# Reordering the gate path (normed-row transpose, its PSUM copy and the gate matmuls) against the hidden-layer transposes in the pipelined GNN loop

A Trainium2 kernel in raw Bass, reviewed for correctness before it was run.

## The reference

~~~python
import numpy as np
import jax
import jax.numpy as jnp
def _softmax(x, axis=-1):
    return jax.nn.softmax(x, axis=axis)
def _gelu(x):
    return jax.nn.gelu(x, approximate=True)
def _silu(x):
    return jax.nn.silu(x)
def _sigmoid(x):
    return jax.nn.sigmoid(x)
def _layernorm(x, axis=-1, eps=1e-05):
    m = jnp.mean(x, axis=axis, keepdims=True)
    v = jnp.var(x, axis=axis, keepdims=True)
    return (x - m) / jnp.sqrt(v + eps)
def _scatter_add(tgt, idx, src, axis=0):
    return tgt.at[idx].add(src)
def _segment_sum(src, seg, n):
    return jax.ops.segment_sum(src, seg, n)
kernel_name = 'mk_adj_ffn_d1_adj_r2_1599d5'
def setup_inputs(seed: int=0):
    np.random.seed(seed)
    _w = jnp.asarray
    def _rec_inputs():
        import jax
        import jax.numpy as jnp
        _gk = jax.random.key(seed)
        x = -0.0002928 + 1 * jax.random.normal(jax.random.fold_in(_gk, 1), (8, 1024, 128), jnp.float32)
        _a = jax.random.bernoulli(jax.random.fold_in(_gk, 2), 0.00195312, (8, 1024, 1024))
        _a = jnp.logical_or(_a, jnp.swapaxes(_a, -1, -2))
        _a = jnp.logical_or(_a, jnp.eye(1024, dtype=bool))
        _af = _a.astype(jnp.float32)
        _af = _af * jax.random.uniform(jax.random.fold_in(_gk, 3), (8, 1024, 1024), jnp.float32, 0.05, 1)
        adj = _af
        return (x, adj)
    x, adj = _rec_inputs()
    def _L0_gnn_setup():
        import jax, jax.numpy as jnp
        import numpy as np
        B, N, D, H = (8, 1024, 128, 512)
        RMS_EPS = 1e-06
        def _rmsnorm(h, w, eps=RMS_EPS):
            var = jnp.mean(jnp.square(h), axis=-1, keepdims=True)
            return h * jax.lax.rsqrt(var + eps) * w
        key = jax.random.key(seed)
        ks = jax.random.split(key, 5)
        x = jax.random.normal(ks[0], (B, N, D), dtype=jnp.float32)
        adjacency = jax.random.uniform(ks[1], (B, N, N), dtype=jnp.float32)
        epsilon = jnp.zeros((), dtype=jnp.float32)
        W1 = jax.random.normal(ks[2], (D, H), dtype=jnp.float32) * (1.0 / np.sqrt(D))
        b1 = jnp.zeros((H,), dtype=jnp.float32)
        rms_weight = jnp.ones((H,), dtype=jnp.float32)
        W2 = jax.random.normal(ks[3], (H, D), dtype=jnp.float32) * (1.0 / np.sqrt(H))
        b2 = jnp.zeros((D,), dtype=jnp.float32)
        return {'x': x, 'adjacency': adjacency, 'epsilon': epsilon, 'W1': W1, 'b1': b1, 'rms_weight': rms_weight, 'W2': W2, 'b2': b2}
    _L0_gnn_all = _L0_gnn_setup()
    _L0_gnn_in = {k: v for k, v in _L0_gnn_all.items() if k in ('epsilon', 'W1', 'b1', 'rms_weight', 'W2', 'b2')}
    del _L0_gnn_all
    def _L0_ffn_setup():
        import jax, jax.numpy as jnp
        import numpy as np
        B, S, D, H, E, K = (8, 4096, 128, 512, 8, 2)
        key = jax.random.key(seed)
        ks = jax.random.split(key, 7)
        s_in = 1.0 / np.sqrt(D)
        s_hid = 1.0 / np.sqrt(H)
        return {'x': jax.random.normal(ks[0], (B, S, D), dtype=jnp.float32), 'Wg': jax.random.uniform(ks[1], (E, D), jnp.float32, -s_in, s_in), 'bg': jax.random.uniform(ks[2], (E,), jnp.float32, -s_in, s_in), 'W1': jax.random.uniform(ks[3], (E, H, D), jnp.float32, -s_in, s_in), 'b1': jax.random.uniform(ks[4], (E, H), jnp.float32, -s_in, s_in), 'W2': jax.random.uniform(ks[5], (E, D, H), jnp.float32, -s_hid, s_hid), 'b2': jax.random.uniform(ks[6], (E, D), jnp.float32, -s_hid, s_hid)}
    _L0_ffn_all = _L0_ffn_setup()
    _L0_ffn_in = {k: v for k, v in _L0_ffn_all.items() if k in ('Wg', 'bg', 'W1', 'b1', 'W2', 'b2')}
    del _L0_ffn_all
    return {'x': x, 'adj': adj, 'L0_gnn_epsilon': _L0_gnn_in['epsilon'], 'L0_gnn_W1': _L0_gnn_in['W1'], 'L0_gnn_b1': _L0_gnn_in['b1'], 'L0_gnn_rms_weight': _L0_gnn_in['rms_weight'], 'L0_gnn_W2': _L0_gnn_in['W2'], 'L0_gnn_b2': _L0_gnn_in['b2'], 'L0_ffn_Wg': _L0_ffn_in['Wg'], 'L0_ffn_bg': _L0_ffn_in['bg'], 'L0_ffn_W1': _L0_ffn_in['W1'], 'L0_ffn_b1': _L0_ffn_in['b1'], 'L0_ffn_W2': _L0_ffn_in['W2'], 'L0_ffn_b2': _L0_ffn_in['b2']}
def reference(x, adj, L0_gnn_epsilon, L0_gnn_W1, L0_gnn_b1, L0_gnn_rms_weight, L0_gnn_W2, L0_gnn_b2, L0_ffn_Wg, L0_ffn_bg, L0_ffn_W1, L0_ffn_b1, L0_ffn_W2, L0_ffn_b2):
    import jax
    import jax.numpy as jnp
    def _L0_gnn_ref(x, adjacency, epsilon, W1, b1, rms_weight, W2, b2):
        import jax, jax.numpy as jnp
        import numpy as np
        B, N, D, H = (8, 1024, 128, 512)
        RMS_EPS = 1e-06
        def _rmsnorm(h, w, eps=RMS_EPS):
            var = jnp.mean(jnp.square(h), axis=-1, keepdims=True)
            return h * jax.lax.rsqrt(var + eps) * w
        neighbor_sum = jnp.einsum('bnm,bmd->bnd', adjacency, x)
        agg = epsilon * x + neighbor_sum
        h = jnp.einsum('bnd,dh->bnh', agg, W1) + b1
        h = jax.nn.silu(_rmsnorm(h, rms_weight))
        out = jnp.einsum('bnh,hd->bnd', h, W2) + b2
        return out
    def _L0_ffn_ref(x, Wg, bg, W1, b1, W2, b2):
        import jax, jax.numpy as jnp
        import numpy as np
        B, S, D, H, E, K = (8, 4096, 128, 512, 8, 2)
        gate_scores = jnp.einsum('bsd,ed->bse', x, Wg) + bg
        topk_scores, topk_idx = jax.lax.top_k(gate_scores, K)
        topk_probs = jax.nn.softmax(topk_scores, axis=-1)
        combine = jnp.sum(topk_probs[..., None] * jax.nn.one_hot(topk_idx, E, dtype=x.dtype), axis=-2)
        out = jnp.zeros_like(x)
        for e in range(E):
            h = jax.nn.relu(jnp.einsum('bsd,hd->bsh', x, W1[e]) + b1[e])
            y = jnp.einsum('bsh,dh->bsd', h, W2[e]) + b2[e]
            out = out + combine[..., e:e + 1] * y
        return out
    x = x + _L0_gnn_ref(_layernorm(x, axis=-1), adj, L0_gnn_epsilon, L0_gnn_W1, L0_gnn_b1, L0_gnn_rms_weight, L0_gnn_W2, L0_gnn_b2)
    x = x + _L0_ffn_ref(_layernorm(x, axis=-1), L0_ffn_Wg, L0_ffn_bg, L0_ffn_W1, L0_ffn_b1, L0_ffn_W2, L0_ffn_b2)
    return x
_drawn_inputs = setup_inputs
def setup_inputs(seed=0):
    import zlib
    import numpy as np
    out = dict(_drawn_inputs(seed))
    spreads = {'L0_gnn_b1': (0.0, 0.1), 'L0_gnn_rms_weight': (1.0, 0.2), 'L0_gnn_b2': (0.0, 0.1)}
    factors = {'L0_ffn_b1': 4.563, 'L0_ffn_b2': 3.608}
    for name, (base, spread) in spreads.items():
        noise = np.random.default_rng([zlib.crc32(name.encode()), seed]).standard_normal(out[name].shape)
        drawn = base * np.exp(spread * noise) if base else spread * noise
        out[name] = jnp.asarray(drawn.astype(out[name].dtype))
    for name, factor in factors.items():
        out[name] = (out[name] * factor).astype(out[name].dtype)
    return out
~~~

## The kernel before

This version passed the check below.

Parts that the change does not touch are left out, as marked.

~~~python
from contextlib import ExitStack
import numpy as np
import concourse.bass as bass
from concourse import mybir
FP32 = mybir.dt.float32
FP32R = mybir.dt.float32r
BF16 = mybir.dt.bfloat16
I32 = mybir.dt.int32
ALU = mybir.AluOpType
ACT = mybir.ActivationFunctionType
AX = mybir.AxisListType
P = 128
TILE = 256
def build(nc, x, adj, eps, W1, b1, rms_w, W2, b2, Wg, bg, F1, fb1, F2, fb2, out):
    B, N, D = x.shape
    H = W1.shape[1]
    E = Wg.shape[0]
    TOK = B * N
    NT = TOK // P
    TPB = N // P
    GT = 4
    GTOK = GT * P
    NG = NT // GT
    GPB = TPB // GT
    assert GPB == 2
    HC = H // P
    J = TILE // P
    NTILE = (2 * TOK + E * (TILE - 1)) // TILE
    MAXT = -(-TOK // TILE)
    R = TOK + TILE
    SPARE = NTILE - -(-2 * TOK // TILE)
    ID, GAP = D, D + 1
    ROW = D + 2
    CB1, CB2 = 0, HC
    BROW = CB2 + D
    WROW = 2 * H + BROW
    BIG = 3.0e38
    NOWHERE = 2 * TOK + TILE
    EARLY = 2 * GTOK * (NG - 2) // E // TILE
    assert EARLY * TILE * E <= 2 * GTOK * (NG - 2) and EARLY >= 4
    CH = 8
    NTX = -(-NTILE // 4) * 4
    NQ = NTX // 4
    RPT = 16 * J
    MIN_LOW = -(-(2 * TOK - TOK) // TILE)
    MIN_REAL = -(-2 * TOK // TILE)
    NCH = NT // CH
    slots = nc.dram_tensor("slots", [E * R + SPARE * TILE, ROW], FP32, kind="Internal").ap()
    parts = nc.dram_tensor("parts", [2 * TOK, D], FP32, kind="Internal").ap()
    ctx = ExitStack()
    with ctx:
        def sb(name, shape, dt=FP32):
            return ctx.enter_context(nc.sbuf_tensor(name, shape, dt))
        def sem(name):
            return ctx.enter_context(nc.semaphore(name))
# ... lines 56 to 82 left out
        NS = HC + E * HC + E
# ... lines 84 to 170 left out
        def bank(name):
            return ctx.enter_context(nc.psum_tensor(name, [P, 512], FP32))
        ps_t = [bank(f"ps_t{i}") for i in range(2)]
        ps_agg = [bank(f"ps_agg{i}") for i in range(2)]
        ps_h = [bank(f"ps_h{i}") for i in range(2)]
        ps_y = bank("ps_y")
        ps_g = bank("ps_g")
        h_last = (ps_h[0], ps_h[1], ps_agg[0], ps_agg[1])
        def w_bank(e, i):
            return (ps_t, (ps_y, ps_g))[e][i] if e < 2 else (ps_agg, ps_h, ps_t)[(e - 2) % 3][i]
        def hT_bank(par, c):
            return (ps_y, ps_agg[1 - par], ps_h[0], ps_h[1])[c]
        s_x0 = sem("x0_in")
        s_xr = sem("x_rest_in")
# ... lines 185 to 268 left out
        BY_DVE, BY_PE = (0, 1, 2, 4, 5, 6), (3, 7)
        FIRST_HALF = NCH // 2
# ... lines 271 to 377 left out
                wait(sp, s_reluD, 2 * (t - 3))
                wait(sp, s_yb, t - 3)
                sp.dma_start(wcur[k].bitcast(FP32),
                             expert_w[:, bass.ds(expert, 1), :].rearrange("p o w -> p (o w)").bitcast(FP32)
                             ).then_inc(s_W1cur[k], 16)
            sp.wait_ge(s_early, 1)
            early_row = sp.value_load(early_table[0:1, 1:2], min_val=0, max_val=(E - 1) * R)
            early_expert = sp.value_load(early_table[0:1, 0:1], min_val=0, max_val=E - 1)
            for t in range(4):
                load_rows(t, t, of_table(t)[0])
            sp.wait_ge(s_wTa, 2 * E)
            sp.wait_ge(s_wTd, E)
            sp.wait_ge(s_fb1c, 1)
            sp.wait_ge(s_fb2, 16)
            for t in range(4):
                load_weights(t, t, of_table(t)[1])
            sp.wait_ge(s_tail, 1)
            fill_tails(sp, range(0, E // 2))
            def landed_counts(i, least):
                return [sp.value_load(landed[0:1, i, k:k + 1], min_val=RPT * ((least + 3 - k) // 4), max_val=RPT * NQ)
                        for k in range(4)]
            def results_landed(counts_):
                for k in range(4):
                    sp.wait_ge(s_ysc[k], counts_[k])
            def load_high(chunks):
                for n in chunks:
                    sp.dma_start(high_part_in[n], parts_t[:, 1, n * CH:(n + 1) * CH, :]).then_inc(s_high[n], 16)
            counts = []
            def load(t, k):
                if t == NTILE - 1:
                    sp.wait_ge(s_landed, 1)
                    counts.append(landed_counts(0, MIN_LOW))
                if t == EARLY:
                    sp.wait_ge(s_table, 1)
                if t >= 4:
                    rows_, expert = of_table(t)
                    load_rows(t, k, rows_)
                    load_weights(t, k, expert)
            second_part(sp, load, 0)
            results_landed(counts[0])
            for n in range(NCH):
                sp.dma_start(low_part_in[n], parts_t[:, 0, n * CH:(n + 1) * CH, :]).then_inc(s_low[n], 16)
            of_half = landed_counts(2, MIN_LOW)
            for k in range(4):
                sp.wait_ge(s_W1cur[k], 16 * ((NTILE + 3 - k) // 4))
            results_landed(of_half)
            load_high(range(FIRST_HALF))
            of_all = landed_counts(1, MIN_REAL)
            results_landed(of_all)
            load_high(range(FIRST_HALF, NCH))
            for n in range(NCH):
                if n in BY_PE:
                    sp.wait_ge(s_sumA, 2 * BY_PE.index(n) + 2)
                else:
                    sp.wait_ge(s_sum, BY_DVE.index(n) + 1)
                sp.dma_start(out_t[:, n], x_all[:, n * CH:(n + 1) * CH, :]).then_inc(s_stored, 16)
            for k in range(4):
                sp.wait_ge(s_ysc[k], added((NTILE + 3 - k) // 4))
            sp.wait_ge(s_stored, 16 * NCH)
        @block.tensor
        def _(pe):
            pe.wait_ge(s_ident, 1)
            def three_passes(out_, w_hi, w_lo, m_hi, m_lo, start, stop):
                pe.matmul(out_, w_hi, m_hi, start=start, stop=False)
                pe.matmul(out_, w_hi, m_lo, start=False, stop=False)
                return pe.matmul(out_, w_lo, m_hi, start=False, stop=stop)
            def transpose_rows(buf, m):
                for j in range(GT):
                    ins = pe.transpose(ps_t[m % 2][:, j * P:(j + 1) * P],
                                       adj_in[buf][:, j, m::TPB], ident[:, :])
                ins.then_inc(s_tp, 1)
            def first_layer(q, tiles, banks):
                for j in tiles:
                    if j < 2:
                        wait(pe, s_silu, 4 * q - 1 + j)
                    elif len(banks) == 2:
                        pe.wait_ge(s_hb, 4 * q + j - 1)
                    js = slice(j * P, (j + 1) * P)
                    three_passes(banks[j % len(banks)][:, :], aggT_hi[:, js], aggT_lo[:, js], W1_hi[:, :], W1_lo[:, :],
                                 start=True, stop=True).then_inc(s_h, 1)
            def transpose_hidden(q, chunks):
                for c in chunks:
                    for j in range(GT):
                        ins = pe.transpose(hT_bank((q + 1) % 2, c)[:, j * P:(j + 1) * P],
                                           hn[:, j, c * P:(c + 1) * P], ident[:, :])
                    ins.then_inc(s_hT, 1)
            def transpose_normed(q, bank_):
                pe.wait_ge(s_row1, q + 1)
                for j in range(GT):
                    ins = pe.transpose(bank_[:, j * P:(j + 1) * P], rows[q % 2][:, 0, j, 0:D], ident[:, :])
                ins.then_inc(s_xT, 1)
            def gate(q):
                pe.wait_ge(s_xTc, q + 1)
                if isinstance(q, int) and q == 0:
                    pe.wait_ge(s_smallc, 1)
                wait(pe, s_base, q)
                for j in range(GT):
                    ins = pe.matmul(ps_g[:, j * E:(j + 1) * E], xn2T[:, j * P:(j + 1) * P], WgT,
                                    start=True, stop=True)
                ins.then_inc(s_gate, 1)
            def rank(q):
                pe.wait_ge(s_both, q + 1)
                pe.matmul(ps_g[:, 0:(GT + 1) * E], earlier[:, :],
                          both[:, :, :].rearrange("p t e -> p (t e)"), start=True, stop=False)
                for j in range(GT):
                    n = GT - j
                    ins = pe.matmul(ps_g[:, (j + 1) * E:(GT + 1) * E].rearrange("p (n e) -> p n e", e=E),
                                    ones[:, :], both[:, j:j + 1, :].broadcast_to([P, n, E]),
                                    start=False, stop=(j == GT - 1))
                ins.then_inc(s_rank, 1)
            def second_layer(q, chunks):
                wait(pe, s_x1, q)
                for c in chunks:
                    pe.wait_ge(s_silu, 4 * q + c + 1)
                    for j in range(GT):
                        ins = pe.matmul(ps_y[:, j * P:(j + 1) * P], siluT[:, c, j * P:(j + 1) * P], W2s[:, c, :],
                                        start=(c == 0 and j == 0), stop=(c == HC - 1 and j == GT - 1))
                if HC - 1 in chunks:
                    ins.then_inc(s_y, 1)
            def keep_busy(bank_, n):
                for i in range(n):
                    pe.transpose(bank_[:, 0:P], ident[:, :], ident[:, :])
            def expert_weights(e):
                if e == 0:
                    pe.wait_ge(s_F1, 16)
                    pe.wait_ge(s_F2, 16)
                    pe.wait_ge(s_lo, TPB * NG)
                wait(pe, s_wTd, e - 2)
                for c in range(HC):
                    ins = pe.transpose(w_bank(e, 0)[:, c * P:(c + 1) * P], F1raw[:, e * HC + c, :], ident[:, :])
                ins.then_inc(s_wT, 1)
                wait(pe, s_wTa, 2 * (e - 2))
                for c in range(HC):
                    ins = pe.transpose(w_bank(e, 1)[:, c * P:(c + 1) * P], F2raw[:, e, c * P:(c + 1) * P], ident[:, :])
                ins.then_inc(s_wT, 1)
            pe.wait_ge(s_epsadd, 4)
            transpose_rows(0, 0)
            transpose_rows(0, 1)
            def step(g, par, b):
                def M(m):
                    if has(g, 0):
                        if par == 0 and m % (TPB // 2) == 0:
                            pe.wait_ge(s_xl, b * 2 + m // (TPB // 2) + 1)
                        pe.wait_ge(s_lo, TPB * g + m + 1)
                        ins = three_passes(ps_agg[par][:, :], xn_hi[:, m, :], xn_lo[:, m, :],
                                           adjT_hi[m % 2][:, :], adjT_lo[m % 2][:, :],
                                           start=(m == 0), stop=(m == TPB - 1))
                        ins.then_inc(s_mm, 1)
                        if m + 2 < TPB:
                            transpose_rows(par, m + 2)
                        elif has(g, -1):
                            if m + 2 == TPB:
                                pe.wait_ge(s_epsadd, 4 * g + 8)
                            transpose_rows(1 - par, m + 2 - TPB)
                if has(g, 1):
                    pe.wait_ge(s_agg, g)
                    if isinstance(g, int) and g == 1:
                        pe.wait_ge(s_W1l, 1)
                    first_layer(g - 1, (0, 1), ps_h)
                M(0)
                if has(g, 1):
                    first_layer(g - 1, (2, 3), ps_h)
                M(1)
                M(2)
                M(3)
                if has(g, 2):
                    q = g - 2
                    transpose_normed(q, ps_y)
                M(4)
                if has(g, 2):
                    q = g - 2
                    gate(q)
                M(5)
                if has(g, 1):
                    pe.wait_ge(s_hn, g)
                    pe.wait_ge(s_hna, g)
                    transpose_hidden(g - 1, (0, 1, 2, 3))
                M(6)
                M(7)
                if has(g, 2):
                    q = g - 2
                    rank(q)
                if has(g, 1):
                    q = g - 1
                    second_layer(q, range(HC))
                if isinstance(g, int) and g == 0:
                    pe.wait_ge(s_const, 16 * 9)
                    pe.transpose(ps_g[:, 0:NS], small[:, :], ident[0:NS, 0:NS]).then_inc(s_smallT, 1)
            first_part(pe, step, NG - 1)
            q = NG - 1
            pe.wait_ge(s_agg, NG)
            first_layer(q, range(GT), h_last)
            expert_weights(0)
            pe.wait_ge(s_x1, NG - 1)
            pe.wait_ge(s_base, NG - 2)
            expert_weights(1)
            pe.wait_ge(s_hb, 4 * q + 1)
            keep_busy(ps_h[0], 20)
            pe.wait_ge(s_hn, NG)
            pe.wait_ge(s_hna, NG)
            pe.wait_ge(s_wTd, 2)
            pe.wait_ge(s_wTa, 4)
            transpose_hidden(q, (0, 1))
            transpose_normed(q - 1, ps_t[0])
            transpose_hidden(q, (2, 3))
            second_layer(q, (0,))
            gate(q - 1)
            pe.wait_ge(s_silu, 4 * q + 2)
            expert_weights(2)
            second_layer(q, (1, 2, 3))
            rank(q - 1)
            for e in range(3, 7):
                expert_weights(e)
            transpose_normed(q, ps_y)
            expert_weights(7)
            gate(q)
            pe.wait_ge(s_wTd, E)
            pe.wait_ge(s_wTa, 2 * E)
            keep_busy(ps_y, 12)
            ps_e = [ps_t[0], ps_t[1]]
            ps_1 = [ps_agg[0], ps_h[0], ps_h[1], ps_agg[1]]
            ps_2 = [ps_y, ps_g]
            def expert_of(t):
                if t < EARLY:
                    return early_expert
                n = t - EARLY
                return pe.value_load(table[n:n + 1, 0:1], min_val=0, max_val=E - 1)
            def of(w, expert):
                return w[:, bass.ds(expert, 1), :].rearrange("p o w -> p (o w)")
            pe.wait_ge(s_early, 1)
            early_expert = pe.value_load(early_table[0:1, 0:1], min_val=0, max_val=E - 1)
            pe.wait_ge(s_wTa, 2 * (E - 1))
            pe.wait_ge(s_wTd, E - 1)
            def tile(t, k):
                if t == 1:
                    rank(NG - 1)
                if t == 3:
                    pe.wait_ge(s_base, NG)
                if t == EARLY + 2:
                    pe.wait_ge(s_table, 1)
                if live(t, 0):
                    pe.wait_ge(s_slot[k], 16 * (t // 4 + 1) if isinstance(t, int) else t * 4 + (16 - 4 * k))
                    wait(pe, s_eTc, t - 1)
                    for j in range(J):
                        ins = pe.transpose(ps_e[k % 2][:, j * P:(j + 1) * P], slot[t % 8][:, j, 0:D], ident[:, :])
                    ins.then_inc(s_eT, 1)
                if live(t, 1):
                    u, ku = t - 1, (k - 1) % 4
                    pe.wait_ge(s_eTc, u + 1)
                    pe.wait_ge(s_W1cur[ku],
                               16 * (u // 4 + 1) if isinstance(u, int) else u * 4 + (16 - 4 * ku))
                    for c in range(HC):
                        wait(pe, s_reluD if c % 2 else s_reluA, 2 * (u - 1) + c // 2 + 1)
                        cs = slice(c * P, (c + 1) * P)
                        three_passes(ps_1[c][:, 0:TILE], W1cur[ku][:, 0, cs], W1cur[ku][:, 1, cs],
                                     xeT_hi[ku % 2], xeT_lo[ku % 2], start=True, stop=True).then_inc(s_l1, 1)
                if live(t, 2):
                    u, ku = t - 2, (k - 2) % 4
                    pe.wait_ge(s_reluA, 2 * u + 2)
                    pe.wait_ge(s_reluD, 2 * u + 2)
                    wait(pe, s_yb, u - 1)
                    expert = expert_of(u)
                    for j in range(J):
                        for c in range(HC):
                            ins = pe.matmul(ps_2[ku % 2][:, j * P:(j + 1) * P], hT[ku % 2][:, c, j * P:(j + 1) * P],
                                            of(W2e, expert)[:, c * D:(c + 1) * D],
                                            start=(c == 0), stop=(c == HC - 1))
                    ins.then_inc(s_l2, 1)
            second_part(pe, tile, 2)
            def half_chunk(a, h):
                return a[:, h * (CH // 2):(h + 1) * (CH // 2), :].rearrange("p t d -> p (t d)")
            for i, n in enumerate(BY_PE):
                pe.wait_ge(s_low[n], 16)
                for h in range(2):
                    bank_ = (ps_agg, ps_h)[i][h]
                    pe.matmul(bank_[:, :], ident[:, :], half_chunk(x_all[:, n * CH:(n + 1) * CH, :], h),
                              start=True, stop=False)
                    pe.matmul(bank_[:, :], ident[:, :], half_chunk(low_part_in[n], h), start=False, stop=False)
            for i, n in enumerate(BY_PE):
                pe.wait_ge(s_high[n], 16)
                for h in range(2):
                    bank_ = (ps_agg, ps_h)[i][h]
                    pe.matmul(bank_[:, :], ident[:, :], half_chunk(high_part_in[n], h),
                              start=False, stop=True).then_inc(s_psum, 1)
        @block.scalar
        def _(act):
            act.wait_ge(s_made, 1)
            act.activation(share[0][:, 0:1], zeros[:, 0:1], ACT.Silu).then_inc(s_warm, 1)
            def copy_weights(e):
                for i, dst in enumerate((W1e[:, e, 0, :], W2e[:, e, :])):
                    act.wait_ge(s_wT, 2 * e + i + 1)
                    act.activation(dst, w_bank(e, i)[:, :], ACT.Copy).then_inc(s_wTa, 1)
            def normalise(b, half):
                if half == 0:
                    act.wait_ge(s_rs1, b + 1)
                    wait(act, s_xl, b * 2)
                for j in range(half * GT, (half + 1) * GT):
                    t = b * TPB + j
                    src = x_all[:, t, :] if isinstance(t, int) else x_all[:, bass.ds(t, 1), :].rearrange("p o d -> p (o d)")
                    ins = act.activation(xn[:, j, :], src, ACT.Identity, bias=shift1[:, j:j + 1], scale=rstd1[:, j:j + 1])
                ins.then_inc(s_xn, 1)
            def high_half(b, i):
                act.wait_ge(s_xn, b * 2 + i + 1)
                h = slice(i * (TPB // 2), (i + 1) * (TPB // 2))
                act.activation(xn_hi[:, h, :], xn[:, h, :], ACT.Copy).then_inc(s_xh, 1)
            def high_part(n, m):
                act.wait_ge(s_tp, n + 1)
                act.activation(adjT_hi[m % 2][:, :], ps_t[m % 2][:, :], ACT.Copy).then_inc(s_hi, 1)
            def sum_squares(q, j):
                if j == 0:
                    wait(act, s_rms, q)
                    wait(act, s_hT, 4 * q)
                act.wait_ge(s_hb, 4 * q + j + 1)
                act.activation(hn[:, j, :], hb[:, j, :], ACT.Square, accum_out=ss[:, j:j + 1]).then_inc(s_ss, 1)
            def scale_hidden(q):
                act.wait_ge(s_rms, q + 1)
                for j in range(GT // 2, GT):
                    ins = act.activation(hn[:, j, :], hb[:, j, :], ACT.Copy, scale=rms_rstd[:, j:j + 1])
                ins.then_inc(s_hna, 1)
            def hidden(q, c):
                if c == 0:
                    wait(act, s_y, q)
                act.wait_ge(s_hT, 4 * q + c + 1)
                act.activation(siluT[:, c, :], hT_bank((q + 1) % 2, c)[:, :], ACT.Silu,
                               scale=rmsT[:, c:c + 1]).then_inc(s_silu, 1)
            def normed(q, bank_):
                act.wait_ge(s_xT, q + 1)
                wait(act, s_gate, q)
                act.activation(xn2T[:, :], bank_[:, :], ACT.Copy).then_inc(s_xTc, 1)
            def second_rows(q):
                act.wait_ge(s_row1, q + 1)
                act.activation(rows[q % 2][:, 1, :, 0:D], rows[q % 2][:, 0, :, 0:D], ACT.Copy).then_inc(s_row2, 1)
            for i in range(2):
                normalise(0, i)
                high_half(0, i)
            high_part(0, 0)
            high_part(1, 1)
            def step(g, par, b):
                def evac(m):
                    if has(g, 0 if m < TPB else -1):
                        high_part(TPB * g + m, m)
                def square(j):
                    if has(g, 1):
                        sum_squares(g - 1, j)
                def silu(c):
                    if has(g, 1):
                        hidden(g - 1, c)
                square(0)
                evac(2)
                square(1)
                evac(3)
                square(2)
                square(3)
                evac(4)
                evac(5)
                if has(g, 2):
                    q = g - 2
                    normed(q, ps_y)
                if isinstance(g, int) and g == 0:
                    act.wait_ge(s_const, 16 * 9)
                    act.activation(W1_hi[:, :], W1_raw, ACT.Copy).then_inc(s_W1h, 1)
                if isinstance(g, int) and g == 1:
                    act.wait_ge(s_smallc, 1)
                    act.activation(biases[:, :, CB1:CB1 + HC], fb1T.rearrange("p (e c) -> p e c", c=HC),
                                   ACT.Copy).then_inc(s_fb1c, 1)
                if has(g, 1):
                    scale_hidden(g - 1)
                evac(6)
                if par == 1 and has(g, -1):
                    normalise(b + 1, 0)
                evac(7)
                silu(0)
                silu(1)
                evac(8)
                silu(2)
                silu(3)
                if par == 1 and has(g, -1):
                    high_half(b + 1, 0)
                evac(9)
                if has(g, 0):
                    act.wait_ge(s_mm, TPB * g + TPB)
                    act.activation(aggT_hi[:, :], ps_agg[par][:, :], ACT.Copy).then_inc(s_aggh, 1)
                if par == 1 and has(g, -1):
                    normalise(b + 1, 1)
                    high_half(b + 1, 1)
                if has(g, 2):
                    q = g - 2
                    second_rows(q)
            first_part(act, step, NG - 1)
            q = NG - 1
            for j in range(GT):
                sum_squares(q, j)
            copy_weights(0)
            copy_weights(1)
            scale_hidden(q)
            hidden(q, 0)
            hidden(q, 1)
            normed(q - 1, ps_t[0])
            hidden(q, 2)
            hidden(q, 3)
            act.activation(share[0][:, 0:1], zeros[:, 0:1], ACT.Sigmoid).then_inc(s_warm, 1)
            copy_weights(2)
            second_rows(q - 1)
            for e in range(3, 7):
                copy_weights(e)
            normed(q, ps_y)
            copy_weights(7)
            second_rows(q)
            act.wait_ge(s_warm, 2)
            ps_1 = [ps_agg[0], ps_h[0], ps_h[1], ps_agg[1]]
            ps_e = [ps_t[0], ps_t[1]]
            def tile(t, k):
                if live(t, 0):
                    act.wait_ge(s_eT, t + 1)
                    wait(act, s_l1, 4 * (t - 1))
                    act.activation(xeT_hi[k % 2], ps_e[k % 2][:, 0:TILE], ACT.Copy).then_inc(s_eTh, 1)
                    act.wait_ge(s_slot[k], 16 * (t // 4 + 1) if isinstance(t, int) else t * 4 + (16 - 4 * k))
                    wait(act, s_ye, t - 3)
                    act.activation(share[k][:, :], slot[t % 8][:, :, GAP], ACT.Sigmoid).then_inc(s_share, 1)
                if live(t, 1):
                    u, ku = t - 1, (k - 1) % 4
                    for c in (0, 2):
                        act.wait_ge(s_l1, 4 * u + c + 1)
                        wait(act, s_l2, u - 1)
                        act.activation(hT[ku % 2][:, c, :], ps_1[c][:, 0:TILE], ACT.Relu,
                                       bias=bcur[ku][:, CB1 + c:CB1 + c + 1]).then_inc(s_reluA, 1)
                if live(t, 2):
                    u, ku = t - 2, (k - 2) % 4
                    act.wait_ge(s_share, u + 1)
                    act.wait_ge(s_yb, u + 1)
                    wait(act, s_ysc[ku], added(u // 4) if isinstance(u, int) else (u - ku) * (4 * J))
                    for j in range(J):
                        ins = act.activation(ye[ku][:, j, :], yb[ku % 2][:, j, :], ACT.Copy, scale=share[ku][:, j:j + 1])
                    ins.then_inc(s_ye, 1)
                if 1 <= t <= E // 2:
                    if t == 1:
                        act.wait_ge(s_tail, 1)
                    fill_tails(act, (E // 2 + t - 1,))
            second_part(act, tile, 2)
            for i, n in enumerate(BY_PE):
                for h in range(2):
                    t = n * CH + h * (CH // 2)
                    act.wait_ge(s_psum, 2 * i + h + 1)
                    act.activation(x_all[:, t:t + CH // 2, :].rearrange("p t d -> p (t d)"),
                                   (ps_agg, ps_h)[i][h][:, :], ACT.Copy).then_inc(s_sumA, 1)
        @block.gpsimd
        def _(pool):
            order = Order(pool, s_pool, 6)
            order.step(0)
            pool.memset(ident[:, :], 0.0)
            pool.memset(minus_half[:, :], -0.5)
            pool.memset(ln_eps[:, :], 1e-5)
            pool.memset(zeros[:, :], 0.0)
            pool.memset(rms_eps[:, :], 1e-6 * H)
            pool.memset(earlier[:, :], 1.0)
            pool.memset(pad_rows[:, :, :], 0.0)
            order.link(pool.memset(ones[:, :], 1.0))
            pool.affine_select(out=ident[:, :], in_=ident[:, :], compare_op=ALU.not_equal, fill=1.0, base=0,
                               pattern=[[-1, P]], channel_multiplier=1).then_inc(s_ident, 1)
            pool.affine_select(out=earlier[:, :], in_=earlier[:, :], compare_op=ALU.is_gt, fill=0.0, base=0,
                               pattern=[[1, P]], channel_multiplier=-1)
            pool.iota(result_row[:, :], [[1, NT]], base=0, channel_multiplier=NT,
                      allow_small_or_imprecise_dtypes=True)
            pool.iota(falling[:, :, :], [[0, GT], [-1, E]], base=E, channel_multiplier=0,
                      allow_small_or_imprecise_dtypes=True)
            pool.iota(base0[:, :], [[R, E]], base=0, channel_multiplier=0, allow_small_or_imprecise_dtypes=True)
            pool.iota(step_k[:, :, :], [[0, E], [TILE, MAXT]], base=0, channel_multiplier=0,
                      allow_small_or_imprecise_dtypes=True)
            pool.iota(t_idx[:, :], [[0, 1]], base=0, channel_multiplier=1, allow_small_or_imprecise_dtypes=True)
            for i in range(3):
                pool.iota(t_at[:, i, :, :], [[1, 4], [4, NQ]], base=-EARLY, channel_multiplier=0,
                          allow_small_or_imprecise_dtypes=True)
            pool.iota(upto[:, :, :], [[1, E], [-1, E]], base=0, channel_multiplier=0,
                      allow_small_or_imprecise_dtypes=True)
            order.link(pool.memset(pad_rows[:, :, ID:ID + 1].bitcast(I32), NOWHERE))
            pool.memset(both_pad := both[:, GT:GT + 1, :], 0.0).then_inc(s_made, 1)
            pool.wait_ge(s_eps, 16)
            order.link(pool.tensor_scalar(eps_ident[:, :], ident[:, :], epss[:, 0:1], 1.0, ALU.mult, ALU.mult))
            def inv_sqrt(square_, eps_, scratch, result, n, s_done):
                order.link(pool.tensor_tensor(scratch, square_, eps_[:, 0:n], ALU.add))
                pool.tensor_tensor(result, scratch, minus_half[:, 0:n], ALU.pow).then_inc(s_done, 1)
            def ln1_factors():
                order.link(pool.tensor_tensor(ve1[:, :], mv1[:, :, 1], ln_eps[:, :], ALU.add))
                order.link(pool.tensor_tensor(rstd1[:, :], ve1[:, :], minus_half[:, :], ALU.pow))
                order.link(pool.tensor_tensor(ve1[:, :], mv1[:, :, 0], rstd1[:, :], ALU.mult))
                pool.tensor_tensor(shift1[:, :], zeros[:, :], ve1[:, :], ALU.subtract).then_inc(s_rs1, 1)
            def add_eps(g, par, b):
                pool.wait_ge(s_adj[par], 16 * b + 16)
                for j in range(GT):
                    own = adj_in[par][:, j, par * GT + j::TPB]
                    pool.tensor_tensor(own, own,
                                       eps_ident[:, :], ALU.add).then_inc(s_epsadd, 1)
            def x_plus_b2(b):
                xv = x_all[:, bass.ds(b * TPB, TPB), :] if not isinstance(b, int) else x_all[:, b * TPB:(b + 1) * TPB, :]
                pool.tensor_tensor(xv, xv, b2s[:, None, :].broadcast_to([P, TPB, D]), ALU.add).then_inc(s_xb, 1)
            pool.wait_ge(s_mv1, 1)
            ln1_factors()
            add_eps(0, 0, 0)
            order.end()
            fills = [0]
            def rest_by_fill():
                wait(pool, s_rest, fills[0])
                pool.memset(pause[:, :], 0.0).then_inc(s_rest, 1)
                fills[0] += 1
            def rest_by_b2(b, n):
                xv = x_all[:, b * TPB + n, :]
                ins = pool.tensor_tensor(xv, xv, b2s[:, :], ALU.add)
                if n == TPB - 1:
                    ins.then_inc(s_xb, 1)
            def scatter_rows(q, c, b=None):
                for j in range(GT):
                    pool.indirect_dma_start(
                        out=slots, out_offset=bass.IndirectOffsetOnAxis(ap=dest[q % 2][:, c, j:j + 1], axis=0),
                        in_=rows[q % 2][:, c, j, :], in_offset=None,
                        bounds_check=E * R - 1, oob_is_err=True).then_inc(s_scat[q % 2], 16)
                    if b is None:
                        rest_by_fill()
                    else:
                        rest_by_b2(b, c * GT + j)
            def ln2_factors(q):
                pool.wait_ge(s_mv2, q + 1)
                wait(pool, s_row1, q)
                inv_sqrt(mv2[:, :, 1], ln_eps, ve2[:, :], rstd2[:, :], GT, s_rs2)
            def rms_factors(q):
                pool.wait_ge(s_ss, 4 * q + 4)
                wait(pool, s_hn, q)
                wait(pool, s_hna, q)
                inv_sqrt(ss[:, :], rms_eps, rms_var[:, :], rms_rstd[:, :], GT, s_rms)
            def step(g, par, b):
                order.step((g + 1) * 6)
                if has(g, 3):
                    pool.wait_ge(s_dest, g - 2)
                    pool.wait_ge(s_row2, g - 2)
# ... lines 911 to 961 left out
        def _(dve):
# ... lines 963 to 1057 left out
            def add_second_layer(q):
                dve.wait_ge(s_y, q + 1)
                dve.wait_ge(s_xb, (q + 2) // 2)
                xv = x_all[:, q * GT:(q + 1) * GT, :] if isinstance(q, int) else x_all[:, bass.ds(q * GT, GT), :]
                dve.tensor_tensor(xv, ps_y[:, :].rearrange("p (t d) -> p t d", d=D), xv, ALU.add).then_inc(s_x1, 1)
            low_half(0, 0)
            low_half(0, 1)
# ... lines 1065 to 1210 left out
            ps_1 = [ps_agg[0], ps_h[0], ps_h[1], ps_agg[1]]
            ps_2 = [ps_y, ps_g]
            def tile(t, k):
                if live(t, 0):
# ... lines 1215 to 1255 left out
_INS = ["x", "adj", "L0_gnn_epsilon", "L0_gnn_W1", "L0_gnn_b1", "L0_gnn_rms_weight", "L0_gnn_W2", "L0_gnn_b2",
        "L0_ffn_Wg", "L0_ffn_bg", "L0_ffn_W1", "L0_ffn_b1", "L0_ffn_W2", "L0_ffn_b2"]
def kernel(**inputs):
# ... lines 1259 to 1262 left out
    for name in _INS:
# ... lines 1264 to 1267 left out
        args.append(nc.dram_tensor(f"in_{name}", a.shape, mybir.dt.from_np(a.dtype), kind="ExternalInput").ap())
    shape = inputs["x"].shape
    tokens = shape[0] * shape[1]
    args.append(nc.dram_tensor("out_0", (tokens, shape[2]), FP32, kind="ExternalOutput").ap())
# ... lines 1272 to 1275 left out
~~~

## The change

In each steady-state trip, group g is aggregated, g-1 goes through its hidden layer, and g-2 is normalised and gated. The change takes the gate work of g-2 off the path of g-1. PE transposes the normalised rows after `M(4)`, sends the hidden transposes first, and runs the gate matmuls after them. ScalarE likewise runs `scale_hidden(g - 1)` before the copy `normed(q, ps_y)`, so `s_hna` rises earlier and PE waits less.

~~~diff
--- before.py
+++ after.py
@@ -539,20 +539,20 @@
                     first_layer(g - 1, (2, 3), ps_h)
                 M(1)
                 M(2)
                 M(3)
+                M(4)
                 if has(g, 2):
                     q = g - 2
                     transpose_normed(q, ps_y)
-                M(4)
-                if has(g, 2):
-                    q = g - 2
-                    gate(q)
                 M(5)
                 if has(g, 1):
                     pe.wait_ge(s_hn, g)
                     pe.wait_ge(s_hna, g)
                     transpose_hidden(g - 1, (0, 1, 2, 3))
+                if has(g, 2):
+                    q = g - 2
+                    gate(q)
                 M(6)
                 M(7)
                 if has(g, 2):
                     q = g - 2
@@ -729,11 +729,8 @@
                 square(2)
                 square(3)
                 evac(4)
                 evac(5)
-                if has(g, 2):
-                    q = g - 2
-                    normed(q, ps_y)
                 if isinstance(g, int) and g == 0:
                     act.wait_ge(s_const, 16 * 9)
                     act.activation(W1_hi[:, :], W1_raw, ACT.Copy).then_inc(s_W1h, 1)
                 if isinstance(g, int) and g == 1:
@@ -741,8 +738,11 @@
                     act.activation(biases[:, :, CB1:CB1 + HC], fb1T.rearrange("p (e c) -> p e c", c=HC),
                                    ACT.Copy).then_inc(s_fb1c, 1)
                 if has(g, 1):
                     scale_hidden(g - 1)
+                if has(g, 2):
+                    q = g - 2
+                    normed(q, ps_y)
                 evac(6)
                 if par == 1 and has(g, -1):
                     normalise(b + 1, 0)
                 evac(7)
~~~

## The check

The check is the build for the chip, then a run in the instruction-level simulator with its race detector on. The run must end, and the outputs must be finite and agree with the reference within bounds. The ways it can end:

A. it passes
B. a data race: two accesses to the same memory (SBUF, PSUM or DRAM) that nothing orders, a PSUM bank conflict among them
C. a semaphore race: a wait that different increments can meet, or an increment or clear that is not ordered with a wait and can change what the wait sees
D. deadlock or hang: instructions wait on each other for ever, whether the build finds the cycle, the simulator stops, or the run times out
E. NaN or inf turns up in an output or on the way
F. wrong values: finite, but they differ from the reference by more than the check allows
G. a read of memory that was never written or still holds another tile's data, or an access out of bounds
H. the build refuses the kernel: no space, an operand or instruction that the hardware rules do not allow, or a check of the builder such as low-precision accumulation
I. the chip stops the program with an error

## The review, before the run

**ps_y, the bank the move touches.** It has several users in one trip.
- `transpose_normed(q, ps_y)` with q = g-2 writes it on PE.
- `normed(q, ps_y)` reads it on ScalarE into `xn2T` and raises `s_xTc`.
- `transpose_hidden(g - 1, ...)` chunk 0 writes it on PE, because `hT_bank` returns `(ps_y, ps_agg[1 - par], ps_h[0], ps_h[1])[c]`.
- `hidden(g - 1, 0)` reads it on ScalarE.
- `second_layer` writes it, and DVE reads it in `add_second_layer`.

Before the change, PE ran `gate(q)` ahead of `transpose_hidden`. The first line of `gate` is `pe.wait_ge(s_xTc, q + 1)`. Besides protecting `xn2T`, that wait held PE until ScalarE had finished reading `ps_y`.

Now `gate(q)` stands after `transpose_hidden`. Between the two writes of `ps_y`, PE has only `M(5)`, `s_hn >= g` and `s_hna >= g`. Does any of these imply that `normed(q)` is done?
- `M(5)` waits for `s_lo >= 8g + 6`. That follows `evac(5)`, which ScalarE issues before `normed`. It gives no order.
- `s_hna >= g` is raised by `scale_hidden(g - 1)`. The change also moved `normed` behind that call, so the count reaches g one step before the read starts. In the old ScalarE order, `s_hna` would at least have come after `normed`.
- `s_hn` comes from DVE scaling its half of `hn`. Its inputs are `hb` and `rms_rstd`, from `s_ss` through Pool; none comes from `xn2T` or `s_xTc`. The DVE body is not shown, but an order through the gate would need `s_gate`, which PE now raises only after this wait.

**Trip g = 2, q = 0.** PE writes the rows of group 0 into `ps_y`; `s_xT` = 1. ScalarE finishes `scale_hidden(1)`; `s_hna` = 2. PE's wait `s_hna >= 2` is met, and once `s_hn` is 2 it transposes `hn` chunk 0 into `ps_y[:, 0:512]`. ScalarE meanwhile begins reading all 512 columns for `normed(0)`. This is a write after a read in the same bytes with no edge between them, and the two are likely to coincide. The Trainium skill's PSUM page says that a TensorE write meeting a ScalarE read in one bank and quadrant raises a collision error and spoils the read. If PE wins outright, `xn2T` holds hidden activations and the routing is wrong. The pattern repeats up to g = NG-1 = 15.

**Deadlock.** On the visible engines the new order is live.
- `normed` needs `s_xT`, raised before `M(5)`.
- `evac(6)` and `evac(7)` need row transposes issued in `M(4)` and `M(5)`.
- `M(6)` needs `evac(6)`, which follows `normed`, which does not need `M(6)`.
- `silu(0)` needs `s_hT`, raised before `gate`.

The open point is DVE. If it waits for `s_gate` before producing `s_hn`, PE and DVE block each other. Its order is hidden; placing `s_hn` first is the natural choice.

**Found safe.**
- `xn2T`: `normed` waits `s_gate >= q`, and `gate` still waits `s_xTc`.
- `ps_g`: `gate` still waits `s_base >= q`, and `rank` waits `s_both`.
- `transpose_normed` against the older `add_second_layer` read: `s_row1` should follow the x1 add that feeds those rows.
- `second_layer` against `hidden(.., 0)`: the `s_silu` wait covers it.
- The tail uses `ps_t[0]` and then `ps_y` with its own waits, and is unchanged.
- Semaphore totals per trip are unchanged; no shape, dtype or allocation changes.

Least trust: `transpose_hidden(g - 1, (0, 1, 2, 3))` ahead of the `s_xTc` wait. Putting `pe.wait_ge(s_xTc, q + 1)` before it would close the hole.

A 2%, B 82%, C 1%, D 9%, E 1%, F 4%, G 1%, H 0%, I 0%.

Forecast: B.

## The result

The version failed with a data race.

~~~text
PsumBankConflict: PSUM bank conflict (core 0): PE WRITE(ps_y) and the earlier Activation READ(ps_y) both use PSUM bank 6, partitions 0-31, and nothing orders them: the earlier instruction is Activation instruction #64 and engine PE is only synchronized with Activation instructions through #63. Two engines may not access one 2048-byte PSUM bank within the same 32-partition quadrant at the same time, reads included and whether or not their bytes overlap (here partitions 0-127 on Activation and 0-127 on PE): the bank is one single-ported RAM per partition and the hardware does not arbitrate. On trn2 the NEFF runs to completion and NRT reports TRAINIUM_NC_ERROR_TYPE_PSUM_COLLISION (NRT_EXEC_COMPLETED_WITH_ERR, code 1004), a colliding read can return corrupted data and a colliding Activation or DVE write is mostly dropped; measured for every pairing of a PE write, an Activation read or write and a DVE read or write in one block, clean across quadrants and across banks. Order the two with a semaphore wait, or put them on different banks. (neuron-cc's scheduler fences such pairs, in a pass concourse does not run; Tile serializes the accesses to each PSUM bank.)
Prior Instruction I-9749 : ACT Activation wait:S[xn2_transposed]>=1 out=[dt.float32@xn2T_set:[[512, 128], [1, 512]]] in=[dt.float32@ps_y_set:[[512, 128], [1, 512]], 0, 1, 0] func=ActivationFunctionType.Copy  update:S[xn2T_ready]++1
Current Instruction I-3063 :  PE Matmult wait:S[hn_second_half_ready]>=2 out=[dt.float32@ps_y_set:[[512, 128], [1, 128]]] in=[dt.float32@ident_set:[[128, 128], [1, 128]], dt.float32@hn_set:[[2048, 128], [1, 128]]] start_tensor_calc=True stop_tensor_calc=True is_transpose=True tile_size=(128, 128) tile_position=(0, 0) 
~~~

## The repair

A later version passed the same check. Against the failing version:

~~~diff
--- before.py
+++ after.py
@@ -431,36 +431,39 @@
                 else:
                     sp.wait_ge(s_sum, BY_DVE.index(n) + 1)
                 sp.dma_start(out_t[:, n], x_all[:, n * CH:(n + 1) * CH, :]).then_inc(s_stored, 16)
             for k in range(4):
                 sp.wait_ge(s_ysc[k], added((NTILE + 3 - k) // 4))
             sp.wait_ge(s_stored, 16 * NCH)
         @block.tensor
         def _(pe):
             pe.wait_ge(s_ident, 1)
-            def three_passes(out_, w_hi, w_lo, m_hi, m_lo, start, stop):
+            def two_passes(out_, w_hi, w_lo, m_hi, start):
                 pe.matmul(out_, w_hi, m_hi, start=start, stop=False)
-                pe.matmul(out_, w_hi, m_lo, start=False, stop=False)
-                return pe.matmul(out_, w_lo, m_hi, start=False, stop=stop)
+                pe.matmul(out_, w_lo, m_hi, start=False, stop=False)
             def transpose_rows(buf, m):
                 for j in range(GT):
                     ins = pe.transpose(ps_t[m % 2][:, j * P:(j + 1) * P],
                                        adj_in[buf][:, j, m::TPB], ident[:, :])
                 ins.then_inc(s_tp, 1)
             def first_layer(q, tiles, banks):
                 for j in tiles:
                     if j < 2:
                         wait(pe, s_silu, 4 * q - 1 + j)
                     elif len(banks) == 2:
                         pe.wait_ge(s_hb, 4 * q + j - 1)
                     js = slice(j * P, (j + 1) * P)
-                    three_passes(banks[j % len(banks)][:, :], aggT_hi[:, js], aggT_lo[:, js], W1_hi[:, :], W1_lo[:, :],
-                                 start=True, stop=True).then_inc(s_h, 1)
+                    out_ = banks[j % len(banks)][:, :]
+                    pe.matmul(out_, aggT_hi[:, js], W1_hi[:, :], start=True, stop=False)
+                    pe.matmul(out_, aggT_hi[:, js], W1_lo[:, :], start=False, stop=False)
+                    if j == 0:
+                        pe.wait_ge(s_agg, q + 1)
+                    pe.matmul(out_, aggT_lo[:, js], W1_hi[:, :], start=False, stop=True).then_inc(s_h, 1)
             def transpose_hidden(q, chunks):
                 for c in chunks:
                     for j in range(GT):
                         ins = pe.transpose(hT_bank((q + 1) % 2, c)[:, j * P:(j + 1) * P],
                                            hn[:, j, c * P:(c + 1) * P], ident[:, :])
                     ins.then_inc(s_hT, 1)
             def transpose_normed(q, bank_):
                 pe.wait_ge(s_row1, q + 1)
                 for j in range(GT):
@@ -512,66 +515,67 @@
                 ins.then_inc(s_wT, 1)
             pe.wait_ge(s_epsadd, 4)
             transpose_rows(0, 0)
             transpose_rows(0, 1)
             def step(g, par, b):
                 def M(m):
                     if has(g, 0):
                         if par == 0 and m % (TPB // 2) == 0:
                             pe.wait_ge(s_xl, b * 2 + m // (TPB // 2) + 1)
+                        pe.wait_ge(s_hi, TPB * g + m + 1)
+                        two_passes(ps_agg[par][:, :], xn_hi[:, m, :], xn_lo[:, m, :], adjT_hi[m % 2][:, :],
+                                   start=(m == 0))
                         pe.wait_ge(s_lo, TPB * g + m + 1)
-                        ins = three_passes(ps_agg[par][:, :], xn_hi[:, m, :], xn_lo[:, m, :],
-                                           adjT_hi[m % 2][:, :], adjT_lo[m % 2][:, :],
-                                           start=(m == 0), stop=(m == TPB - 1))
-                        ins.then_inc(s_mm, 1)
+                        pe.matmul(ps_agg[par][:, :], xn_hi[:, m, :], adjT_lo[m % 2][:, :],
+                                  start=False, stop=(m == TPB - 1)).then_inc(s_mm, 1)
                         if m + 2 < TPB:
                             transpose_rows(par, m + 2)
                         elif has(g, -1):
                             if m + 2 == TPB:
                                 pe.wait_ge(s_epsadd, 4 * g + 8)
                             transpose_rows(1 - par, m + 2 - TPB)
                 if has(g, 1):
-                    pe.wait_ge(s_agg, g)
+                    pe.wait_ge(s_aggh, g)
                     if isinstance(g, int) and g == 1:
                         pe.wait_ge(s_W1l, 1)
                     first_layer(g - 1, (0, 1), ps_h)
                 M(0)
                 if has(g, 1):
                     first_layer(g - 1, (2, 3), ps_h)
                 M(1)
                 M(2)
                 M(3)
+                if has(g, 2):
+                    q = g - 2
+                    transpose_normed(q, ps_y)
                 M(4)
                 if has(g, 2):
                     q = g - 2
-                    transpose_normed(q, ps_y)
+                    gate(q)
                 M(5)
                 if has(g, 1):
                     pe.wait_ge(s_hn, g)
                     pe.wait_ge(s_hna, g)
                     transpose_hidden(g - 1, (0, 1, 2, 3))
-                if has(g, 2):
-                    q = g - 2
-                    gate(q)
                 M(6)
                 M(7)
                 if has(g, 2):
                     q = g - 2
                     rank(q)
                 if has(g, 1):
                     q = g - 1
                     second_layer(q, range(HC))
                 if isinstance(g, int) and g == 0:
                     pe.wait_ge(s_const, 16 * 9)
                     pe.transpose(ps_g[:, 0:NS], small[:, :], ident[0:NS, 0:NS]).then_inc(s_smallT, 1)
             first_part(pe, step, NG - 1)
             q = NG - 1
-            pe.wait_ge(s_agg, NG)
+            pe.wait_ge(s_aggh, NG)
             first_layer(q, range(GT), h_last)
             expert_weights(0)
             pe.wait_ge(s_x1, NG - 1)
             pe.wait_ge(s_base, NG - 2)
             expert_weights(1)
             pe.wait_ge(s_hb, 4 * q + 1)
             keep_busy(ps_h[0], 20)
             pe.wait_ge(s_hn, NG)
             pe.wait_ge(s_hna, NG)
@@ -617,26 +621,30 @@
                     pe.wait_ge(s_table, 1)
                 if live(t, 0):
                     pe.wait_ge(s_slot[k], 16 * (t // 4 + 1) if isinstance(t, int) else t * 4 + (16 - 4 * k))
                     wait(pe, s_eTc, t - 1)
                     for j in range(J):
                         ins = pe.transpose(ps_e[k % 2][:, j * P:(j + 1) * P], slot[t % 8][:, j, 0:D], ident[:, :])
                     ins.then_inc(s_eT, 1)
                 if live(t, 1):
                     u, ku = t - 1, (k - 1) % 4
-                    pe.wait_ge(s_eTc, u + 1)
+                    pe.wait_ge(s_eTh, u + 1)
                     pe.wait_ge(s_W1cur[ku],
                                16 * (u // 4 + 1) if isinstance(u, int) else u * 4 + (16 - 4 * ku))
                     for c in range(HC):
                         wait(pe, s_reluD if c % 2 else s_reluA, 2 * (u - 1) + c // 2 + 1)
                         cs = slice(c * P, (c + 1) * P)
-                        three_passes(ps_1[c][:, 0:TILE], W1cur[ku][:, 0, cs], W1cur[ku][:, 1, cs],
-                                     xeT_hi[ku % 2], xeT_lo[ku % 2], start=True, stop=True).then_inc(s_l1, 1)
+                        two_passes(ps_1[c][:, 0:TILE], W1cur[ku][:, 0, cs], W1cur[ku][:, 1, cs],
+                                   xeT_hi[ku % 2], start=True)
+                        if c == 0:
+                            pe.wait_ge(s_eTc, u + 1)
+                        pe.matmul(ps_1[c][:, 0:TILE], W1cur[ku][:, 0, cs], xeT_lo[ku % 2],
+                                  start=False, stop=True).then_inc(s_l1, 1)
                 if live(t, 2):
                     u, ku = t - 2, (k - 2) % 4
                     pe.wait_ge(s_reluA, 2 * u + 2)
                     pe.wait_ge(s_reluD, 2 * u + 2)
                     wait(pe, s_yb, u - 1)
                     expert = expert_of(u)
                     for j in range(J):
                         for c in range(HC):
                             ins = pe.matmul(ps_2[ku % 2][:, j * P:(j + 1) * P], hT[ku % 2][:, c, j * P:(j + 1) * P],
@@ -724,30 +732,30 @@
                         hidden(g - 1, c)
                 square(0)
                 evac(2)
                 square(1)
                 evac(3)
                 square(2)
                 square(3)
                 evac(4)
                 evac(5)
+                if has(g, 2):
+                    q = g - 2
+                    normed(q, ps_y)
                 if isinstance(g, int) and g == 0:
                     act.wait_ge(s_const, 16 * 9)
                     act.activation(W1_hi[:, :], W1_raw, ACT.Copy).then_inc(s_W1h, 1)
                 if isinstance(g, int) and g == 1:
                     act.wait_ge(s_smallc, 1)
                     act.activation(biases[:, :, CB1:CB1 + HC], fb1T.rearrange("p (e c) -> p e c", c=HC),
                                    ACT.Copy).then_inc(s_fb1c, 1)
                 if has(g, 1):
                     scale_hidden(g - 1)
-                if has(g, 2):
-                    q = g - 2
-                    normed(q, ps_y)
                 evac(6)
                 if par == 1 and has(g, -1):
                     normalise(b + 1, 0)
                 evac(7)
                 silu(0)
                 silu(1)
                 evac(8)
                 silu(2)
                 silu(3)
~~~

## Which parts matter

Each of these was run through the same check:

- only the part of the repair at lines 543 to 546 (from `M(4)`) of the failing version: failed with a data race ("PsumBankConflict: PSUM bank conflict (core 0): PE WRITE(ps_g) and the earlier DVE READ(ps_g) both use PSUM bank 7, partitions 0-31, and nothing orders them: the earlier instruction is DVE instruction #96 and engine PE is only synchronized with DVE instructions through #94. Two engines may not access one 2048-byte PSUM bank within the same 32-partition quadrant at the same time, reads included and whether or not their bytes overlap (here partitions 0-127 on DVE and 0-127 on PE): the bank is one single-ported RAM per partition and the hardware does not arb")
- only the part of the repair at lines 552 to 568 (from `if has(g, 2):`) of the failing version: failed with a data race, as before
- only the part of the repair at lines 733 to 744 (from `if isinstance(g, int) and g == 0:`) of the failing version: passed the check

## Why

**The fault.** Two of PE's writes to `ps_y` within one trip have a ScalarE read in between. `transpose_normed(q, ps_y)` writes it for q = g-2, `normed(q, ps_y)` copies it into `xn2T`, and `transpose_hidden(g - 1, (0, 1, 2, 3))` writes it again, because `hT_bank` returns `ps_y` for c = 0. The second write must come after the copy.

In the passing version two things ordered it.
- On PE, `gate(q)` stood before `transpose_hidden`, and its first line is `pe.wait_ge(s_xTc, q + 1)`, which `normed` raises.
- On ScalarE, `normed` stood before `scale_hidden(g - 1)`. The wait `pe.wait_ge(s_hna, g)` therefore also covered the copy.

The change removed both. `gate(q)` now follows `transpose_hidden`, and `normed` follows `scale_hidden`.

**How the message arises.** The Activation instruction waits for `S[xn2_transposed]>=1`, which is `s_xT >= q + 1` with q = 0, so g = 2. The PE instruction waits for `S[hn_second_half_ready]>=2`, which is `s_hna >= g` at g = 2.

The instruction numbers agree. Counting the printed activations:
- 13 come before the first step.
- 10 belong to g = 0, reaching #23.
- 30 belong to g = 1, reaching #53.
- At g = 2 there are four squares and four `evac` copies, reaching #61.
- `scale_hidden(1)` adds two, reaching #63, and `normed(0)` is #64.

The increment of `s_hna` that PE needs sits on #63. That is why PE "is only synchronized with Activation instructions through #63", while the read of `ps_y` is #64.

**What cures it.** The part at lines 733 to 744, run alone, passed. It only puts `normed(q, ps_y)` back in front of `scale_hidden(g - 1)`. The increment of `s_hna` then comes from an instruction after the copy on the same in-order engine, so PE's existing wait orders the write after the read. This is a real ordering edge, not a silenced check. It holds even though `gate` still follows `transpose_hidden`.

**The PE parts.** The part from line 543 alone failed elsewhere, on `ps_g`. By its line range it puts `gate(q)` after `M(4)`, while the later `gate(q)` at line 552 stays. The gate would then run twice. The first run raises `s_gate`, and the second writes `ps_g` with its waits already met while DVE may be reading. That fits the PE write against a DVE read, and the `ps_y` report is gone. The extent of this part is inferred from the line numbers.

The part from line 552 alone takes the late `gate` away without putting it back earlier. Nothing on PE then waits for `s_xTc` before `transpose_hidden`, and it failed as before.

**Unrelated lines.** `two_passes`, the split waits on `s_hi` and `s_lo`, the switch from `s_agg` to `s_aggh`, and the `s_eTh` wait in `tile` are not needed to cure this fault.

**Not settled.** Putting PE's order back in full while leaving the changed ScalarE order was not run. The review's remedy, `pe.wait_ge(s_xTc, q + 1)` before `transpose_hidden`, was not run either. Both would supply the missing edge by the code.

## On a chip

It could do real harm: the Trainium skill's page "PSUM — Partial Sum Buffer" says that a TensorE write meeting a ScalarE read in one bank and quadrant raises a collision error (status 1004) and mostly returns wrong data to the reader. By the code, a spoiled `xn2T` would feed the gate matmuls and could change the routing. Whether the two accesses overlap in time on a chip is not shown.

## The review in hindsight

The forecast and the place were both right. The deciding step was to ask which remaining wait could stand in for `s_xTc`, and to reject `s_hna` with "The change also moved `normed` behind that call, so the count reaches g one step before the read starts." That is the gap between #63 and #64 in the tool's message, and the trip named, g = 2 with q = 0, is the trip in the message.

The remark "In the old ScalarE order, `s_hna` would at least have come after `normed`" pointed at the part that passed alone. The review did not follow it to a repair and offered an extra wait on PE instead, which was not run. The runs show that putting back the ScalarE order alone was enough to pass the check.

## What to carry to other kernels

When work is moved within an engine's stream, list every bank it shares with its neighbours and ask which wait ordered the reuse. That wait may sit inside a helper that serves another buffer, as the wait on `s_xTc` in `gate` did.

An increment on a ScalarE instruction says nothing about the instructions issued after it on that engine, so a read moved behind the increment is no longer covered by a wait for that count. Here `gate` could move past the second write as long as `normed` stayed ahead of `scale_hidden`; moving both left no edge.
